# A change to a kernel

A Trainium2 kernel in Tile. Each change is traced through the code before it is run; then its result is given, and at the end why.

## The inputs

From the reference program:

~~~python
kernel_name = 'mk_perceiver_d2_seqx_r4_c8f04e'
~~~

The reference program's inputs, by name, type and shape:

~~~text
x: float32 [2, 256, 256]
ctx_1024: float32 [2, 4096, 256]
mask_1x1xSxS2_ik0: int32 [1, 1, 256, 4096]
L0_attn_W_DQ: float32 [256, 32]
L0_attn_b_DQ: float32 [32]
L0_attn_W_UQ: float32 [32, 1024]
L0_attn_b_UQ: float32 [1024]
L0_attn_W_DKV: float32 [256, 32]
L0_attn_b_DKV: float32 [32]
L0_attn_W_UK: float32 [32, 1024]
L0_attn_b_UK: float32 [1024]
L0_attn_W_UV: float32 [32, 1024]
L0_attn_b_UV: float32 [1024]
L0_attn_W_QR: float32 [32, 256]
L0_attn_b_QR: float32 [256]
L0_attn_W_KR: float32 [256, 32]
L0_attn_b_KR: float32 [32]
L0_attn_W_O: float32 [1024, 256]
L0_attn_b_O: float32 [256]
L0_ffn_gate_w: float32 [8, 256]
L0_ffn_we_gate: float32 [8, 256, 688]
L0_ffn_we_up: float32 [8, 256, 688]
L0_ffn_we_down: float32 [8, 688, 256]
L0_ffn_sw_gate: float32 [256, 688]
L0_ffn_sw_up: float32 [256, 688]
L0_ffn_sw_down: float32 [688, 256]
L1_xattn_w_out: float32 [256, 256]
L1_xattn_b_out: float32 [256]
L1_attn_Wq: float32 [256, 256]
L1_attn_bq: float32 [256]
L1_attn_Wk: float32 [256, 256]
L1_attn_bk: float32 [256]
L1_attn_Wv: float32 [256, 256]
L1_attn_bv: float32 [256]
L1_ffn_sim_matrix: float32 [256, 16]
L1_ffn_gates: float32 [16]
L1_ffn_q_proj: float32 [16, 256, 64]
L1_ffn_k_proj: float32 [16, 256, 64]
L1_ffn_v_proj: float32 [16, 256, 64]
L1_ffn_o_proj: float32 [16, 64, 256]
~~~

## The kernel

This version passes the check below. Parts that the changes do not touch are left out, as marked.

~~~python
import math
from contextlib import ExitStack
import concourse.bass as bass
import concourse.tile as tile
from concourse import mybir
from concourse.masks import make_identity
from concourse._compat import with_exitstack
F32 = mybir.dt.float32
BF16 = mybir.dt.bfloat16
I32 = mybir.dt.int32
AF = mybir.ActivationFunctionType
ALU = mybir.AluOpType
AX = mybir.AxisListType
PSUM = bass.MemoryType.PSUM
P = 128
B, S, D = 2, 256, 256
NT = 4
S2 = 4096
NKC = S2 // P
NEG = -1e20
@with_exitstack
def tile_perceiver(ctx: ExitStack, tc: tile.TileContext, t):
    nc = tc.nc
    def pool(es, name, bufs, space=None):
        kw = {} if space is None else {"space": space}
        return es.enter_context(tc.tile_pool(name=name, bufs=bufs, **kw))
# ... lines 27 to 30 left out
    def evac(out, in_):
        turn[0] ^= 1
        if turn[0]:
            nc.vector.tensor_copy(out, in_)
        else:
            nc.scalar.copy(out, in_)
    def bcast(ap, n):
        return ap.unsqueeze(len(ap.shape)).to_broadcast(list(ap.shape) + [n])
    x = cst.tile([P, NT, D], F32, name="x")
    xn = cst.tile([P, NT, D], F32, name="xn")
    xnT = cst.tile([P, 2, NT * P], F32, name="xnT")
    nc.sync.dma_start(x, t["x"].rearrange("b (q p) d -> p (b q) d", p=P))
    V = big.tile([P, B * NKC, 16 * 17 + 16], F32, name="V")
# ... lines 44 to 47 left out
    ident = cst.tile([P, P], F32, name="ident")
    make_identity(nc, ident)
    identb = cst.tile([P, P], BF16, name="identb")
    nc.vector.tensor_copy(identb, ident)
    eps = cst.tile([P, 1], F32, name="eps")
    nc.gpsimd.memset(eps, 1e-5)
    ones = cst.tile([P, P], F32, name="ones")
    nc.gpsimd.memset(ones, 1.0)
    upper = cst.tile([P, P], F32, name="upper")
# ... lines 57 to 60 left out
    falling = cst.tile([P, 16], F32, name="falling")
    nc.gpsimd.iota(falling, pattern=[[-1, 16]], base=16, channel_multiplier=0, allow_small_or_imprecise_dtypes=True)
    stack = cst.tile([P, 32], F32, name="stack")
    for g in range(4):
        nc.gpsimd.tensor_copy(stack[32 * g : 32 * g + 32, :], ident[32 * g : 32 * g + 32, 32 * g : 32 * g + 32])
    mvc = cst.tile([P, NT, 2], F32, name="mvc")
    mvd = cst.tile([P, NT, 2], F32, name="mvd")
    gw = cst.tile([P, 2, 8], F32, name="gw")
    ready = cst.tile([P, 1], F32, name="ready")
    def get_ready(func):
        tc.keep_in_program_order(nc.scalar.activation(ready, eps, func))
    def layernorm_stats(mv, sm, tt):
        st = sm.tile([P, 6], F32, name="st", bufs=2)
        nc.vector.bn_stats(st, x[:, tt, :])
        nc.vector.bn_aggr(mv[:, tt, :], st)
    def layernorm_T(es, tag, scale_rows=None, mv=None, then=None, between=None, turn=None):
        sm = pool(es, f"ln_{tag}", 1)
        pt, name = turn or (pool(es, f"lnp_{tag}", 2, PSUM), "ps_t")
        if mv is None:
            mv = sm.tile([P, NT, 2], F32, name="mv")
            for tt in range(NT):
                layernorm_stats(mv, sm, tt)
        rstd = sm.tile([P, NT], F32, name="rstd")
        rooted = nc.scalar.activation(rstd, mv[:, :, 1], AF.Sqrt, bias=eps)
        if then is not None:
            get_ready(then)
        nc.vector.reciprocal(rstd, rstd)
        if scale_rows is not None:
            nc.vector.tensor_mul(
                rstd.rearrange("p (b q) -> p b q", q=2), rstd.rearrange("p (b q) -> p b q", q=2),
                scale_rows.unsqueeze(1).to_broadcast([P, 2, 2]),
            )
        for tt in range(NT):
            nc.vector.tensor_scalar(
                xn[:, tt, :], x[:, tt, :], mv[:, tt, 0:1], rstd[:, tt : tt + 1],
                op0=ALU.subtract, op1=ALU.mult,
            )
        if between is not None:
            between()
        transpose_tokens(pt, xnT, xn, name)
        return rooted
    def transpose_tokens(pt, dst, src, name="ps_t"):
        for k in range(2):
            ps = pt.tile([P, NT * P], F32, name=name)
            for tt in range(NT):
                nc.tensor.transpose(
                    ps[:, tt * P : (tt + 1) * P], src[:, tt, k * P : (k + 1) * P], ident
                )
            evac(dst[:, k, :], ps)
    def chosen_two(sm, vals, n, tag, far):
        rank = falling[:, 0:n].unsqueeze(1).to_broadcast([P, NT, n])
        top = sm.tile([P, NT], F32, name=f"top{tag}")
        both = sm.tile([P, 2, NT, n], F32, name=f"sel{tag}")
        sel = [both[:, i] for i in range(2)]
        rest = sm.tile([P, NT, n], F32, name=f"rest{tag}")
        for i, v in enumerate((vals, rest)):
            s = sel[i]
            nc.vector.reduce_max(top, v, axis=AX.X)
            nc.vector.tensor_tensor(s, v, bcast(top, n), ALU.is_equal)
            nc.vector.tensor_tensor(s, s, rank, ALU.mult)
            nc.vector.reduce_max(top, s, axis=AX.X)
            nc.vector.tensor_tensor(s, s, bcast(top, n), ALU.is_equal)
            if i == 0:
                nc.vector.scalar_tensor_tensor(rest, s, -far, vals, op0=ALU.mult, op1=ALU.add)
        return both
    maskN = big.tile([P, 2, S2], BF16, name="maskN")
    maskA = big.tile([P, 8, S], BF16, name="maskA")
    maskM = big.tile([P, 24, S], I32, name="maskM")
    anyq = big.tile([P, 2], F32, name="anyq")
    anyb = big.tile([P, S], BF16, name="anyb")
    def step_tiles(s):
        return (2 - 2 * (s % 2), 3 - 2 * (s % 2)), s // 2
    added_tiles = sorted(step_tiles(s)[0][0] * 8 + 2 * step_tiles(s)[1] for s in (1, 3, 5, 7))
    by_vector = [step_tiles(6)[0][0] * 8 + 2 * step_tiles(6)[1]]
    ADDED = {kt: 2 * n for n, kt in enumerate(added_tiles)}
    KEPT = {kt: 2 * n for n, kt in enumerate(k for k in range(0, NKC, 2) if k not in ADDED)}
    TILES, ALWAYS = 15, 9
    dr = pool(ctx, "dram", 1, bass.MemoryType.DRAM)
    xnd = dr.tile([NT * P, D], F32, name="xnd")
    eod = dr.tile([TILES * P, D], F32, name="eod")
    onesd = dr.tile([8, P], F32, name="onesd")
    zerosd = dr.tile([4, 64], F32, name="zerosd")
    maxd = dr.tile([32, S], F32, name="maxd")
    nc.scalar.dma_start(onesd, ones[0:8, :])
    pad = cst.tile([P, 2, 32], F32, name="pad")
# ... lines 146 to 149 left out
    with ExitStack() as es:
# ... lines 151 to 153 left out
        FB = 1024
        def load_ctx(e, fb):
            ct = ctp.tile([P, 2, FB], F32, name="ct")
            nc.sync.dma_start(
                ct, t["ctxT"][e].rearrange("(k p) f -> p k f", p=P)[:, :, fb * FB : (fb + 1) * FB]
            )
            n0 = e * NKC + fb * (FB // P)
            cn = ctp.tile([P, FB // P, D], F32, name="cn")
            nc.sync.dma_start(
                cn,
                t["ctx"][e, fb * FB : (fb + 1) * FB, :].rearrange("(n p) d -> p n d", p=P),
# ... lines 165 to 172 left out
        pp = pool(es, "ph", 3, PSUM)
        pa = pool(es, "pacc", 2, PSUM)
        w1 = wm.tile([P, 2, 2, 97], F32, name="w1")
        nc.vector.memset(w1, 0.0)
        b1 = wm.tile([97, 2], F32, name="b1")
        nc.vector.memset(b1, 0.0)
        for j, at, n in ((0, 0, "DQ"), (0, 64, "DQ"), (1, 0, "DKV"), (1, 64, "KR")):
# ... lines 180 to 186 left out
        wO = wt.tile([P, 8, D], F32, name="wO")
        nc.gpsimd.dma_start(wO, t["L0_attn_W_O"].rearrange("(h p) c -> p h c", p=P))
        wup = wt.tile([33, 3, 1024], F32, name="wup")
        for j, n in enumerate(("UQ", "UK", "UV")):
            nc.gpsimd.dma_start(wup[0:32, j, :], t[f"L0_attn_W_{n}"])
            nc.gpsimd.dma_start(wup[32:33, j, :], t[f"L0_attn_b_{n}"].unsqueeze(0))
        wqr = wt.tile([33, 256], F32, name="wqr")
        nc.gpsimd.dma_start(wqr[0:32, :], t["L0_attn_W_QR"])
        nc.gpsimd.dma_start(wqr[32:33, :], t["L0_attn_b_QR"].unsqueeze(0))
        up = wt.tile([P, 3, 8, 64], F32, name="up")
# ... lines 197 to 201 left out
        M = wm.tile([96, 8, 64], F32, name="M")
        nc.vector.memset(M, 0.0)
        N4 = wm.tile([P, 2, D], F32, name="N4")
        bO = wm.tile([P, D], F32, name="bO")
        nc.gpsimd.dma_start(bO, t["L0_attn_b_O"].partition_broadcast(P))
        with nc.allow_non_contiguous_dma(reason="small"):
            nc.gpsimd.dma_start(gw, t["gate_wT"].rearrange("(k p) e -> p k e", p=P))
        def factor(j):
            pv = pp.tile([P, 2, D], F32, name="ph").rearrange("p a b -> p (a b)").rearrange("p (h c) -> p h c", c=64)
            for h in range(8):
                nc.tensor.transpose(pv[:, h, 0:33], wup[:, j, h * P : (h + 1) * P], ident[0:33, 0:33])
            nc.scalar.copy(up[:, j, :, 0:33], pv[:, :, 0:33])
        def mla_weights():
            for j in range(1, 3):
                factor(j)
            pm = pp.tile([P, 2, D], F32, name="ph")
# ... lines 218 to 229 left out
            pn = pp.tile([P, 2, D], F32, name="ph")
# ... lines 231 to 237 left out
        def mla_bias():
            pb = pp.tile([P, 2, D], F32, name="ph")
# ... lines 240 to 245 left out
            rows = ctp.tile([P, 2, FB], F32, name="ct")[:, 0, 0:D]
            nc.scalar.copy(rows, pb[:, 0, :])
            pb = pp.tile([P, 2, D], F32, name="ph")
            nc.tensor.matmul(pb[:, 0, :], lhsT=ones, rhs=rows, start=True, stop=True)
            nc.vector.tensor_add(bO, pb[:, 0, :], bO)
        anyp = mp.tile([P, 2, 8], F32, name="anyp")
        def mask_part(i, pp):
            if i < 16:
                qb, c = i // 8, i % 8
                mi = mp.tile([P, 512], I32, name="mi", bufs=2)
                nc.scalar.dma_start(mi, t["mask"][0, 0, qb * P : (qb + 1) * P, c * 512 : (c + 1) * 512])
                dst = maskN[:, qb, c * 512 : (c + 1) * 512]
                nc.vector.tensor_scalar(dst, mi, 0.0, NEG, op0=ALU.is_equal, op1=ALU.mult)
                nc.vector.reduce_max(anyp[:, qb, c : c + 1], dst, axis=AX.X)
            elif i == 16:
                nc.vector.reduce_max(anyq, anyp, axis=AX.X)
                nc.vector.tensor_scalar(anyq, anyq, NEG / 2, None, op0=ALU.is_gt)
                rows = mp.tile([P, 2, P], F32, name="anyrows")
                nc.vector.tensor_copy(rows, bcast(anyq, P))
                pq = pp.tile([P, 2, D], F32, name="ph")
# ... lines 266 to 271 left out
            else:
                kt = 2 * (i - 17)
                mi = mp.tile([P, 512], I32, name="mi", bufs=2)
                v = mi.rearrange("p (n q) -> p n q", q=S)
                nc.scalar.dma_start(v, t["maskT"][kt * P : (kt + 2) * P, :].rearrange("(n p) q -> p n q", p=P))
                rows = anyb.unsqueeze(1).to_broadcast([P, 2, S])
                if kt in ADDED:
                    dst = maskA[:, ADDED[kt] : ADDED[kt] + 2, :]
                    nc.vector.scalar_tensor_tensor(dst, v, 0.0, rows, op0=ALU.is_equal, op1=ALU.mult)
                    nc.vector.tensor_scalar(dst, dst, NEG, None, op0=ALU.mult)
                else:
                    dst = maskM[:, KEPT[kt] : KEPT[kt] + 2, :]
                    nc.vector.scalar_tensor_tensor(dst, v, 0.0, rows, op0=ALU.is_equal, op1=ALU.mult)
                    nc.vector.tensor_scalar(dst, dst, -1.0, 1.0, op0=ALU.mult, op1=ALU.add)
        def columns(s):
            return 17 + min(16, max(0, (3 * (s - 20) + 1) // 2))
        pairs = [(e, fc) for e in range(B) for fc in range(0, NKC, 2)]
        acc = {}
        def second(e, fc, g, cn):
            for j in range(2):
                for qb in range(2):
                    nc.tensor.matmul(
# ... lines 294 to 296 left out
                        start=(fc + j == 0),
                        stop=(fc + j == NKC - 1),
                    )
            if fc + 2 == NKC:
                for qb in range(2):
                    xs = x[:, e * 2 + qb, :]
                    nc.vector.tensor_add(xs, acc[e][qb], xs)
        waiting = None
        for e, fc in pairs:
            fb = fc // 8
            if fc % 8 == 0:
                nxt = (e, fb + 1) if fb + 1 < 4 else (e + 1, 0)
                if nxt[0] < B:
                    cts[nxt] = load_ctx(*nxt)
            if fc == 0:
                acc[e] = [pa.tile([P, D], F32, name=f"acc{qb}") for qb in range(2)]
            ct, cn = cts[(e, fb)]
            ph = pp.tile([P, 2, D], F32, name="ph")
# ... lines 315 to 321 left out
            g = gp.tile([P, 2, D], F32, name="g")
# ... lines 323 to 326 left out
            s = e * 16 + fc // 2
            with tc.issue_after(gelu.ins):
                for i in (s,) if s < 16 else (16,) if s == 19 else range(columns(s), columns(s + 1)):
                    mask_part(i, pp)
        second(*waiting)
        get_ready(AF.Sqrt)
        factor(0)
        layernorm_T(es, "b", then=AF.Exp, between=mla_weights, turn=(pp, "ph"))
        mla_bias()
    with ExitStack() as es:
# ... lines 337 to 342 left out
        scale = 1.0 / math.sqrt(128 + 32)
        cq = wk.tile([P, NT * P], F32, name="cq")
        ck_ = wk.tile([P, NT * P], F32, name="ck_")
        nc.gpsimd.memset(cq[96:128, :], 0.0)
        for j, (dst, m) in enumerate(((ck_, 96), (cq, 97))):
            jj = 1 - j
            pc = p_sc.tile([P, 512], F32, name="sc")
# ... lines 350 to 354 left out
        ckv = wk.tile([P, NT, 32], F32, name="ckv")
        G = wk.tile([P, 4, NT * P], F32, name="G")
        def keys_of(p):
            pg = p_sc.tile([P, 512], F32, name="sc")
            for j in range(2):
                nc.tensor.matmul(
                    pg[64 * j : 64 * j + 64, :], lhsT=M[:, 2 * p + j, :], rhs=ck_[0:96, :], start=True, stop=True
                )
            nc.vector.tensor_scalar_mul(G[:, p, :], pg, scale)
        def tokens_of_latents():
            pk = p_j.tile([P, D], F32, name="pj")[:, 0:P].rearrange("p (n c) -> p n c", c=32)
            for tt in range(NT):
                nc.tensor.transpose(pk[:, tt, :], ck_[0:32, tt * P : (tt + 1) * P], ident[0:32, 0:32])
            nc.vector.tensor_copy(ckv, pk)
        def scores(b, p):
            scs = [p_sc.tile([P, 2, S], F32, name="sc") for _ in range(2)]
# ... lines 371 to 378 left out
            for j in range(2):
                sc = scs[j]
                mx = wk2.tile([P, 2], F32, name="mx", bufs=4)
                nc.vector.tensor_reduce(mx, sc, axis=AX.X, op=ALU.max, negate=True)
                pr = wk2.tile([P, 2, S], F32, name="pr", bufs=6)
                den = wk2.tile([P, 2], F32, name="den", bufs=4)
# ... lines 385 to 393 left out
        uT = wk.tile([P, B, 2, S], F32, name="uT")
        def turned_probs(prs):
            prTs = []
            for j in range(2):
                pT = p_t.tile([P, 2, S], F32, name="pT")
# ... lines 399 to 403 left out
                prT = wk2.tile([P, 2, S], F32, name="prT", bufs=8)
# ... lines 405 to 407 left out
        def values(b, grp, prTs):
            pu = p_u.tile([P, S], F32, name="pu")
            for kb in range(2):
                for j in (3, 0, 1, 2):
                    nc.tensor.matmul(
                        pu[32 * j : 32 * j + 32, :], lhsT=ckv[:, 2 * b + kb, :], rhs=prTs[j][:, kb, :],
                        start=(kb == 0), stop=(kb == 1),
                    )
            nc.vector.tensor_copy(uT[:, b, grp, :], pu)
        def project_out(b):
            for qb in range(2):
                tt = b * 2 + qb
                px = p_j.tile([P, D], F32, name="pj")
                for grp in range(2):
                    nc.tensor.matmul(
                        px, lhsT=uT[:, b, grp, qb * P : (qb + 1) * P], rhs=N4[:, grp, :],
                        start=(grp == 0), stop=(grp == 1),
                    )
                nc.vector.tensor_add(x[:, tt, :], px, x[:, tt, :])
                layernorm_stats(mvc, wk, tt)
# ... lines 428 to 432 left out
        def finish_pair(b, p, prs):
            prTs, turned = turned_probs(prs)
            four.extend(prTs)
            if p % 2:
                with tc.issue_after(turned.ins):
                    values(b, p // 2, four)
                four.clear()
                if p == 3:
                    project_out(b)
# ... lines 442 to 454 left out
    with ExitStack() as es:
        wp = pool(es, "moe_w", 2)
        DF = 688
        NC6 = 6
        size = [P] * 5 + [DF - 5 * P]
        def load_expert(e, into=None):
# ... lines 461 to 466 left out
            wg, wu, wd = into or (
                wp.tile([P, 2, DF], F32, name="wg"), wp.tile([P, 2, DF], F32, name="wu"),
                wp.tile([P, NC6, D], F32, name="wd"),
# ... lines 470 to 479 left out
        sm = pool(es, "moe_s", 1)
# ... lines 481 to 483 left out
        steps = sm.tile([P, 4], F32, name="steps")
        nc.gpsimd.iota(steps, pattern=[[P, 4]], base=0, channel_multiplier=0, allow_small_or_imprecise_dtypes=True)
        place = sm.tile([P, P], F32, name="place")
        nc.gpsimd.iota(place, pattern=[[1, P]], base=1, channel_multiplier=0, allow_small_or_imprecise_dtypes=True)
        tiles = sm.tile([P, TILES], F32, name="tiles")
        nc.gpsimd.iota(tiles, pattern=[[1, TILES]], base=0, channel_multiplier=0, allow_small_or_imprecise_dtypes=True)
        token = sm.tile([P, NT], F32, name="token")
        nc.gpsimd.iota(token, pattern=[[P, NT]], base=0, channel_multiplier=1, allow_small_or_imprecise_dtypes=True)
        upto = sm.tile([P, 8, 8], F32, name="upto")
# ... lines 493 to 496 left out
        def token_tile(tt):
            return [xnT[:, k, tt * P : (tt + 1) * P] for k in range(2)]
        def up(xT, w):
            wg, wu, _ = w
            ga = ps.tile([P, 512], F32, name="ga")
            gb = ps.tile([P, 512], F32, name="gb")
            ua = ps.tile([P, 512], F32, name="ua")
# ... lines 504 to 506 left out
            h = hp.tile([P, DF], F32, name="h")
# ... lines 508 to 513 left out
        def turned(h):
            pT = ps.tile([P, 8, P], F32, name="pT")
            for c in range(NC6):
                m = size[c]
                nc.tensor.transpose(pT[0:m, c, :], h[:, c * P : c * P + m], ident)
            hT = hp.tile([P, NC6, P], F32, name="hT")
            nc.scalar.copy(hT[:, 0:4, :], pT[:, 0:4, :])
            nc.vector.tensor_copy(hT[:, 4, :], pT[:, 4, :])
            turned_last[0] = nc.vector.tensor_copy(hT[0 : size[5], 5, :], pT[0 : size[5], 5, :])
            return hT
        def down(hT, w):
            py = ps.tile([P, D], F32, name="py")
            for c in range(NC6):
                m = size[c]
                nc.tensor.matmul(py, lhsT=hT[0:m, c, :], rhs=w[2][0:m, c, :], start=(c == 0), stop=(c == NC6 - 1))
            return py
        def gathered(j, xg=None):
            xg = hp.tile([P, D], F32, name="xg") if xg is None else xg
            nc.gpsimd.indirect_dma_start(
                out=xg, out_offset=None, in_=xnd,
                in_offset=bass.IndirectOffsetOnAxis(ap=slot_token[:, j : j + 1], axis=0),
            )
            return xg
        def slot_tile(xg):
            px = ps2.tile([P, D], F32, name="px")
            for k in range(2):
                nc.tensor.transpose(px[:, k * P : (k + 1) * P], xg[:, k * P : (k + 1) * P], ident)
            xT = hp.tile([P, 2, P], F32, name="xT")
            nc.vector.tensor_copy(xT, px.rearrange("p (k q) -> p k q", k=2))
            return [xT[:, k, :] for k in range(2)]
        def keep(j, py):
            eo = hp.tile([P, D], F32, name="eo")
            nc.scalar.copy(eo, py)
            nc.scalar.dma_start(eod[j * P : (j + 1) * P, :], eo)
        def add_shared(tt, py):
            nc.vector.tensor_add(x[:, tt, :], py, x[:, tt, :])
        pl = ps2.tile([P, D], F32, name="px")[:, 0 : NT * 8].rearrange("p (n e) -> p n e", e=8)
# ... lines 551 to 556 left out
        prob = sm.tile([P, NT, 8], F32, name="prob")
        red = sm.tile([P, NT], F32, name="red")
# ... lines 559 to 564 left out
        two = chosen_two(sm, prob, 8, "moe", 4.0)
        chosen = sm.tile([P, NT, 8], F32, name="chosen")
# ... lines 567 to 569 left out
        pc = ps2.tile([P, D], F32, name="px")[:, 0:64].rearrange("p (a n e) -> p a n e", a=2, e=8)
# ... lines 571 to 573 left out
        before = sm.tile([P, NT + 1, 8], F32, name="before")
# ... lines 575 to 577 left out
        more = sm.tile([P, 8, 4], F32, name="more")
# ... lines 579 to 581 left out
        count = sm.tile([P, 8], F32, name="count")
        nc.vector.reduce_sum(count, more, axis=AX.X)
        sums = sm.tile([P, 8, 8], F32, name="sums")
        nc.vector.tensor_tensor(sums, upto, count.unsqueeze(1).to_broadcast([P, 8, 8]), ALU.mult)
        end = sm.tile([P, 8], F32, name="end")
        nc.vector.reduce_sum(end, sums, axis=AX.X)
        past = sm.tile([1, TILES, 8], F32, name="past")
# ... lines 589 to 591 left out
        which = sm.tile([1, TILES + 1], F32, name="which")
# ... lines 593 to 595 left out
        whichi = sm.tile([1, TILES + 1], I32, name="whichi")
        nc.vector.tensor_copy(whichi, which)
        rank = sm.tile([P, NT, 8], F32, name="rank")
        nc.vector.tensor_add(rank, pc[:, 1], before[:, 0:NT, :])
        part = sm.tile([P, 2, NT, 8], F32, name="part")
        nc.vector.tensor_tensor(part, two, rank.unsqueeze(1).to_broadcast([P, 2, NT, 8]), ALU.mult)
        rk = sm.tile([P, 2, NT], F32, name="rk")
# ... lines 603 to 607 left out
        tl = sm.tile([P, 2, NT], F32, name="tl")
        nc.vector.reduce_sum(tl, part, axis=AX.X)
        over = sm.tile([P, 2, NT, 3], F32, name="over")
# ... lines 611 to 613 left out
        dv = sm.tile([P, 2, NT], F32, name="dv")
# ... lines 615 to 617 left out
        inplace = sm.tile([P, 2, NT, P], F32, name="inplace")
        intile = sm.tile([P, 2, NT, TILES], F32, name="intile")
# ... lines 620 to 628 left out
        pt = ps2.tile([P, D], F32, name="px")[:, 0:TILES]
# ... lines 630 to 635 left out
        slot_token = sm.tile([P, TILES], I32, name="slot_token")
        nc.vector.tensor_copy(slot_token, pt)
        nc.vector.scalar_tensor_tensor(tl, tl, float(P), rk, op0=ALU.mult, op1=ALU.add)
        slot = sm.tile([P, 2, NT], I32, name="slot")
        nc.vector.tensor_scalar_add(slot, tl, -1.0)
        def expert_of(j):
            return nc.values_load(
                whichi[0:1, j : j + 1], engines=[mybir.EngineType.SP], min_val=0, max_val=7,
                skip_runtime_bounds_check_because="a sum of eight comparisons, at most seven by the minimum",
            )
# ... lines 646 to 656 left out
        def rest(j):
            with tc.If(n_tiles > j):
                load_expert(expert_of(j), shared)
                xg = hp.tile([P, D], F32, name="xgr", bufs=1)
                xT = slot_tile(gathered(j, xg))
                keep(j, down(turned(up(xT, shared)), shared))
                if j + 1 < TILES:
                    rest(j + 1)
# ... lines 665 to 671 left out
        G = {}
        for n, u in enumerate(work):
# ... lines 674 to 702 left out
            if u == ("e", 3):
                nc.vector.tensor_tensor(part, two, prob.unsqueeze(1).to_broadcast([P, 2, NT, 8]), ALU.mult)
                cw = sm.tile([P, 2, NT], F32, name="cw")
# ... lines 706 to 710 left out
            if u == ("e", ALWAYS - 1):
                for tt in range(NT):
                    for i in range(2):
                        G[tt, i] = hp.tile([P, D], F32, name="G", bufs=8)
# ... lines 715 to 719 left out
    wh = last.enter_context(tc.tile_pool(name="ha_w", bufs=1, side="right"))
    wq = wh.tile([P, 3, 2, D], F32, name="wq")
    bq = wh.tile([P, 3, 2], F32, name="bq")
    dft = wh.tile([P, 2, D], F32, name="dft")
    gates = wh.tile([P, 16], F32, name="gates")
    sig = wh.tile([P, 16], F32, name="sig")
    with ExitStack() as es:
        kp = pool(es, "xk", 1)
        sm = pool(es, "xa", 2)
        wk = pool(es, "xa1", 1)
        UNITS = [(b, h) for b in range(B) for h in range(16)]
        KEYS = 5
        kbuf = []
        for i in range(KEYS):
            kbuf.append(kp.tile([P, 1024], F32, name=f"keys{i}"))
        def load_keys(u):
            if u >= len(UNITS):
                return
            b, h = UNITS[u]
            for g in range(4):
                nc.sync.dma_start(
                    kbuf[u % KEYS][32 * g : 32 * g + 16, :],
                    t["ctxT"][b, 16 * h : 16 * h + 16, g * 1024 : (g + 1) * 1024],
                )
        def set_ones(i, queues):
            for g in range(4):
                queues[g % len(queues)].dma_start(
                    kbuf[i][32 * g + 16 : 32 * g + 32, :],
                    onesd.rearrange("a b -> (a b)").unsqueeze(0).to_broadcast([16, 1024]),
                )
# ... lines 750 to 752 left out
        wo = wk.tile([P, 2, D], F32, name="wo")
        nc.sync.dma_start(wo, t["w_outT"].rearrange("(k p) c -> p k c", p=P))
        bo = wk.tile([P, D], F32, name="bo")
        nc.gpsimd.dma_start(bo, t["L1_xattn_b_out"].partition_broadcast(P))
        QN = 5
        q0 = wk.tile([P, QN, S], F32, name="q0")
# ... lines 759 to 785 left out
        p_e = pool(es, "xa_e", 3, PSUM)
        p_a = pool(es, "xa_a", 1, PSUM)
        pa = p_a.tile([P, S], F32, name="pav")
        ao = xn
        LEAD = 12
        mxs = {}
        nc.vector.tensor_copy(pad[:, :, 0:16], xn[:, 0:2, 0:16])
        pt = p_e.tile([P, 512], F32, name="pe")[:, 0:S]
# ... lines 794 to 800 left out
        def max_mms(i):
            u, s = divmod(i, 8)
            b, h = UNITS[u]
            qb, c, gp = s // 4, (s // 2) % 2, s % 2
            if s == 3:
                load_keys(u + 2)
                load_queries(u + 2, (nc.sync,))
            if s == 0:
                mxs[u] = sm.tile([P, 2, 4], F32, name="mx", bufs=3)
            pm = p_s.tile([P, 2, 512], F32, name="pm")
            for j in range(2):
                g = 2 * gp + j
                nc.tensor.matmul(
                    pm[:, j, :], lhsT=q0[32 * g : 32 * g + 32, u % QN, qb * P : (qb + 1) * P],
                    rhs=kbuf[u % KEYS][32 * g : 32 * g + 32, c * 512 : (c + 1) * 512], start=True, stop=True,
                )
            junk = sm.tile([P, 2, 512], F32, name="junk", bufs=1)
            view = maskN[:, qb, :].rearrange("p (g c k) -> p g c k", g=4, c=2)[:, 2 * gp : 2 * gp + 2, c, :]
            nc.vector.tensor_tensor_reduce(
                out=junk, in0=pm, in1=view, scale=1.0, scalar=-3.0e38, op0=ALU.add, op1=ALU.max,
                accum_out=mxs[u][:, qb, s % 4 : s % 4 + 1],
            )
        def reduce_max_of(u):
            last_max = nc.vector.tensor_reduce(mneg[:, :, 0], mxs.pop(u), axis=AX.X, op=ALU.max, negate=True)
            rows = sm.tile([P, 2, 32], F32, name="mrows")
            nc.vector.transpose(rows.rearrange("p t i -> p (t i)"), mneg.rearrange("p t i -> p (t i)"))
            nc.sync.dma_start(maxd[u].rearrange("(t n i) -> n t i", t=2, n=4), rows[0:P:32])
            nc.sync.dma_start(q0[16:P:32, u % QN, :], maxd[u].unsqueeze(0).to_broadcast([4, S]))
            return last_max
        mneg = wk.tile([P, 2, 32], F32, name="mneg")
        nc.vector.memset(mneg, 0.0)
        av4 = wk.tile([P, 4, S], F32, name="av4")
        def finish(u):
            nc.scalar.copy(av4[:, u % 4, :], pa)
        def combine_four(u):
            pt = p_e.tile([P, 512], F32, name="pe")[:, 0:S]
            for n in range(4):
                nc.tensor.matmul(pt[32 * n : 32 * n + 32, :], lhsT=stack, rhs=av4[:, n, :], start=True, stop=True)
            avs = sm.tile([P, S], F32, name="avs")
            nc.scalar.copy(avs, pt)
            return avs
        def divide_four(u, avs):
            b, h = UNITS[u - 3]
            pt = p_e.tile([P, 512], F32, name="pe")[:, 0:S]
            for qb in range(2):
                nc.tensor.transpose(pt[:, qb * P : (qb + 1) * P], avs[:, qb * P : (qb + 1) * P], ident)
            ptv = pt.rearrange("p (t n w) -> p t n w", t=2, n=4)
            den = sm.tile([P, 2, 4], F32, name="den4")
            nc.vector.reciprocal(den, ptv[:, :, :, 16])
            return nc.vector.tensor_tensor(
                ao[:, 2 * b : 2 * b + 2, 16 * h : 16 * h + 64].rearrange("p t (n w) -> p t n w", w=16),
                ptv[:, :, :, 0:16], bcast(den, 16), ALU.mult,
            )
        def combine(u):
            b, h = UNITS[u]
            av = av4[:, u % 4, :]
            pt = p_e.tile([P, 512], F32, name="pe")
# ... lines 858 to 862 left out
            den = sm.tile([P, 2], F32, name="den")
            nc.vector.reciprocal(den, ptv[:, :, 16:17].rearrange("p t w -> p (t w)"))
            return nc.vector.tensor_tensor(
                ao[:, 2 * b : 2 * b + 2, 16 * h : 16 * h + 16], ptv[:, :, 0:16], bcast(den, 16), ALU.mult
            )
        held = []
        later = []
        done = summed = divided = None
        n_steps = 8 * len(UNITS)
        for T in range(-LEAD, n_steps + 4):
            i = T + LEAD
            tiles = []
            if 0 <= T < n_steps:
                u, s = divmod(T, 8)
                b, h = UNITS[u]
                gs, tp = step_tiles(s)
                for g in gs:
                    pe = p_e.tile([P, 512], F32, name="pe")
                    kt = g * 8 + 2 * tp
                    added = kt in ADDED
                    if added:
                        nc.tensor.matmul(
                            pe, lhsT=identb, rhs=maskA[:, ADDED[kt] : ADDED[kt] + 2, :].rearrange("p j q -> p (j q)"),
                            start=True, stop=False,
                        )
                    tiles.append((g, kt, pe, added))
            if i < n_steps:
                max_mms(i)
            for kt, e in later:
                mul = nc.vector.scalar_tensor_tensor(
                    e, e, 3.0e38, maskM[:, KEPT[kt] : KEPT[kt] + 2, :], op0=ALU.min, op1=ALU.mult
                )
                if divided is not None:
                    tc.add_manual_dep(
                        mul.ins, divided.ins.name,
                        mybir.DependencyInfo(mybir.DependencyClass.NoSync, mybir.DependencyReason.DATA),
                        reason="order",
                    )
            later = []
            if tiles:
                for j in range(2):
                    for g, kt, pe, added in tiles:
                        k0 = (2 * tp + j) * P
                        nc.tensor.matmul(
                            pe[:, j * S : (j + 1) * S], lhsT=kbuf[u % KEYS][32 * g : 32 * g + 32, k0 : k0 + P],
                            rhs=q0[32 * g : 32 * g + 32, u % QN, :], start=not added, stop=(j == 1 or not added),
                        )
                now = []
                for g, kt, pe, added in tiles:
                    e = sm.tile([P, 2, S], F32, name="e", bufs=10)
                    nc.scalar.activation(e.rearrange("p j q -> p (j q)"), pe, AF.Exp, scale=1.0 / 16.0)
                    if not added:
                        if kt in by_vector or (i >= n_steps and g == gs[0]):
                            later.append((kt, e))
                        else:
                            ei = e.bitcast(I32)
                            nc.gpsimd.tensor_tensor(ei, ei, maskM[:, KEPT[kt] : KEPT[kt] + 2, :], ALU.mult)
                    now.append((kt, e))
                if T == n_steps - 1:
                    tc.keep_in_program_order(nc.scalar.activation(sig, gates, AF.Exp, scale=-1.0))
                    nc.vector.tensor_scalar_add(sig, sig, 1.0)
                    nc.vector.reciprocal(sig, sig)
                    get_ready(AF.Sqrt)
            if summed is not None:
                divided = divide_four(*summed)
                summed = None
            if done is not None and done >= len(UNITS) - 4:
                divided = combine(done)
            elif done is not None and done % 4 == 3:
                summed = (done, combine_four(done))
            done = None
            if len(held) == 3 or (held and not tiles):
                hu, hs, ht = held.pop(0)
                hb, hh = UNITS[hu]
                for j in range(2):
                    for m, (kt, e) in enumerate(ht):
                        n = 2 * j + m
                        nc.tensor.matmul(
                            pa[32 * n : 32 * n + 32, :], lhsT=V[:, hb * NKC + kt + j, 17 * hh : 17 * hh + 32],
                            rhs=e[:, j, :], start=(hs == 0), stop=(hs == 7),
                        )
                if hs == 7:
                    finish(hu)
                    done = hu
            if tiles:
                held.append((u, s, now))
            if i % 8 == 7 and i < n_steps:
                last_max = reduce_max_of(i // 8)
                if i == 7:
                    with tc.issue_after(last_max.ins):
                        for tt in range(NT):
                            nc.vector.tensor_add(x[:, tt, :], x[:, tt, :], bo)
        wqe = wh.tile([P, 3, 2, D], F32, name="wqe")
        wqf = wqe.rearrange("p j m d -> p (j m d)")
        for n0 in (0, 8):
            pm = p_s.tile([P, 2, 512], F32, name="pm")
# ... lines 959 to 965 left out
            nc.vector.tensor_copy(wqf[:, n0 * P : n1 * P], pmf[:, 0 : (n1 - n0) * P])
        if done is not None:
            combine(done)
        transpose_tokens(p_s, xnT, ao, "pm")
        for tt in range(NT):
            po = p_e.tile([P, D], F32, name="pe")
# ... lines 972 to 978 left out
    mvf = wl.tile([P, NT, 2], F32, name="mvf")
    WD = wl.tile([P, 3, 2, D], F32, name="WD")
    bD = wl.tile([P, 3, D], F32, name="bD")
    nc.gpsimd.memset(bD, 0.0)
    with ExitStack() as es:
        p_w = pool(es, "ha_w", 3, PSUM)
        for j in (1, 2, 0):
            pw = p_w.tile([P, 512], F32, name="pw")
# ... lines 987 to 993 left out
        for j in (1, 2, 0):
            pw = p_w.tile([P, 512], F32, name="pw")
# ... lines 996 to 1000 left out
    with ExitStack() as es:
        wk = pool(es, "ha", 1)
        wk2 = pool(es, "ha2", 2)
        idft = wk.tile([P, 2, D], F32, name="idft")
        nc.sync.dma_start(idft, t["idft"].rearrange("(k p) e -> p k e", p=P))
        sim = wl.tile([P, 2, 16], F32, name="sim")
        with nc.allow_non_contiguous_dma(reason="small"):
            nc.sync.dma_start(sim, t["L1_ffn_sim_matrix"].rearrange("(k p) e -> p k e", p=P))
        proj = wl.tile([P, 3, 2, 1024], F32, name="proj")
# ... lines 1010 to 1015 left out
        oproj = wl.tile([P, 8, D], F32, name="oproj")
# ... lines 1017 to 1021 left out
        NR = D // 2 + 1
        def spectrum(j, b):
            pf = ps.tile([P, 2, D], F32, name="pf")
            for tb in range(2):
                tt = 2 * b + tb
                for k in range(2):
                    nc.tensor.matmul(
                        pf[:, tb, :], lhsT=xnT[:, k, tt * P : (tt + 1) * P], rhs=WD[:, j, k, :],
                        start=(k == 0), stop=False,
                    )
                nc.tensor.matmul(pf[:, tb, :], lhsT=ones, rhs=bD[:, j, :], start=False, stop=True)
            return pf
        def magnitudes(eng, sq, tag):
            n = sq.shape[1]
            eng.tensor_tensor(sq[:, :, 1 : NR - 1], sq[:, :, 1 : NR - 1], sq[:, :, NR:D], ALU.add)
            mag = wk2.tile([P, n, NR], F32, name=f"mag{tag}")
            nc.scalar.activation(mag, sq[:, :, 0:NR], AF.Sqrt)
            return mag
        def product_real(out, tmp, a, b_, conj):
            nc.vector.tensor_mul(out[:, :, 0:NR], a[:, :, 0:NR], b_[:, :, 0:NR])
            nc.vector.tensor_mul(tmp, a[:, :, NR:D], b_[:, :, NR:D])
            orr = out[:, :, 1 : NR - 1]
            nc.vector.tensor_tensor(orr, orr, tmp, ALU.add if conj else ALU.subtract)
        def product_imag(out, tmp, a, b_, conj):
            oi = out[:, :, NR:D]
            nc.vector.tensor_mul(oi, a[:, :, NR:D], b_[:, :, 1 : NR - 1])
            nc.vector.tensor_mul(tmp, a[:, :, 1 : NR - 1], b_[:, :, NR:D])
            nc.vector.tensor_tensor(oi, oi, tmp, ALU.subtract if conj else ALU.add)
        xks = {}
        def keys_values(b, fk, fv):
            eng = nc.gpsimd if b else nc.vector
            ks = wk2.tile([P, 2, D], F32, name="ks")
            nc.scalar.copy(ks, fk)
            sq = wk2.tile([P, 4, D], F32, name="sqkv")
            nc.scalar.activation(sq[:, 0:2, :], fk, AF.Square)
            nc.scalar.activation(sq[:, 2:4, :], fv, AF.Square)
            xk = wk2.tile([P, 2, D], F32, name="xk")
            tmp = wk2.tile([P, 2, NR - 2], F32, name="tmp")
            product_real(xk, tmp, fv, ks, False)
            mag = magnitudes(eng, sq, "kv")
            tmp = wk2.tile([P, 2, NR - 2], F32, name="tmp")
# ... lines 1063 to 1070 left out
        def query_magnitudes(fq):
            sq = wk2.tile([P, 2, D], F32, name="sqq")
            nc.scalar.activation(sq, fq, AF.Square)
            mag = magnitudes(nc.gpsimd, sq, "q")
            nc.gpsimd.tensor_scalar_add(mag, mag, 1e-8)
            return mag
        def query_units(fq, mag):
            qn = wk2.tile([P, 2, D], F32, name="qn")
            nc.vector.reciprocal(mag, mag)
            nc.vector.tensor_mul(qn[:, :, 0:NR], fq[:, :, 0:NR], mag)
            nc.vector.tensor_mul(qn[:, :, NR:D], fq[:, :, NR:D], mag[:, :, 1 : NR - 1])
            return qn
        def running_sum(b):
            pc = ps2.tile([P, 2, D], F32, name="pc")
            nc.tensor.matmul(pc[:, 0, :], lhsT=upper, rhs=xks[b][:, 0, :], start=True, stop=True)
            nc.tensor.matmul(pc[:, 1, :], lhsT=ones, rhs=xks[b][:, 0, :], start=True, stop=False)
            nc.tensor.matmul(pc[:, 1, :], lhsT=upper, rhs=xks[b][:, 1, :], start=False, stop=True)
            return pc
        def back(b, pc, qn):
            z = wk2.tile([P, 2, D], F32, name="z")
            tmp = wk2.tile([P, 2, NR - 2], F32, name="tmp")
            product_real(z, tmp, pc, qn, True)
            tmp = wk2.tile([P, 2, NR - 2], F32, name="tmp")
            product_imag(z, tmp, pc, qn, True)
            pt = ps.tile([P, 2, S], F32, name="pf")
# ... lines 1096 to 1098 left out
            zT = wk2.tile([P, 2, S], F32, name="zT")
            nc.scalar.copy(zT, pt)
            po = ps.tile([P, 2, D], F32, name="pf")
# ... lines 1102 to 1121 left out
        sims = wl.tile([P, 2, 16], F32, name="sims")
# ... lines 1123 to 1126 left out
        pg = ps.tile([P, 2, D], F32, name="pf")
        for k in range(2):
            nc.tensor.matmul(pg[:, 0, 0:16], lhsT=ones, rhs=sims[:, k, :], start=(k == 0), stop=(k == 1))
        rs = wl.tile([P, 16], F32, name="rs")
# ... lines 1131 to 1135 left out
    with ExitStack() as es:
# ... lines 1137 to 1141 left out
        pa = pool(es, "me_a", 4, PSUM)
        E = 16
        sq = wk2.tile([P, D], F32, name="sq2")
        rn = wk.tile([P, NT], F32, name="rn")
# ... lines 1146 to 1148 left out
        early = wk.tile([P, 1], F32, name="early")
# ... lines 1150 to 1152 left out
        select = wk.tile([E, E, 64], F32, name="select")
        nc.gpsimd.tensor_copy(select, bcast(ident[0:E, 0:E], 64))
        selectf = select.rearrange("e f d -> e (f d)")
        causal = wk.tile([P, 2, S], F32, name="causal")
# ... lines 1157 to 1161 left out
        pg = pa.tile([P, 2, S], F32, name="pa")
# ... lines 1163 to 1168 left out
        lg = wk.tile([P, NT, E], F32, name="lg")
# ... lines 1170 to 1173 left out
        rw = wk.tile([P, NT, E], F32, name="rw")
        nc.vector.tensor_scalar_max(rw, lg, 0.0)
        red = wk.tile([P, NT], F32, name="red2")
# ... lines 1177 to 1179 left out
        two = chosen_two(wk, lg, E, "me", 1e4)
        sel = two[:, 0]
        nc.vector.tensor_add(sel, two[:, 0], two[:, 1])
        mask = wk.tile([P, NT, E], F32, name="mask")
        nc.vector.tensor_scalar(mask, lg, 0.0, None, op0=ALU.is_gt)
        none = wk.tile([P, NT], F32, name="none")
# ... lines 1186 to 1193 left out
        qkv = wk.tile([P, NT, 4, 64], F32, name="qkv")
        def project(tt, j):
            pp = pb.tile([P, 1024], F32, name="pp")
# ... lines 1197 to 1202 left out
            pw = wk2.tile([P, 1024], F32, name="pw", bufs=3)
# ... lines 1204 to 1215 left out
        def attention(b):
            tts = (2 * b, 2 * b + 1)
            pt = pa.tile([P, 2, S], F32, name="pa")
# ... lines 1219 to 1221 left out
            qkT = wk2.tile([64, 2, S], F32, name="qkT")
            nc.scalar.copy(qkT, pt[0:64])
            yield
            psc = pa.tile([P, 2, S], F32, name="pa")
# ... lines 1226 to 1229 left out
            sc = wk2.tile([P, 2, S], F32, name="sc2")
            mx = wk2.tile([P, 2], F32, name="mx2")
# ... lines 1232 to 1237 left out
            pr = wk2.tile([P, 2, S], F32, name="pr2")
            den = wk2.tile([P, 2], F32, name="den2")
# ... lines 1240 to 1246 left out
            pt = pa.tile([P, 2, S], F32, name="pa")
            for n, tt in enumerate(tts):
                nc.tensor.transpose(pt[0:E, 0, n * P : (n + 1) * P], rw[:, tt, :], ident)
            rwT = wk2.tile([E, S], F32, name="rwT")
            nc.scalar.copy(rwT, pt[0:E, 0, :])
            R = wk2.tile([P, 8, S], F32, name="R")
            for h in range(2):
                pR = pb.tile([P, 1024], F32, name="pp")
# ... lines 1255 to 1262 left out
            pt = pa.tile([P, 2, S], F32, name="pa")
# ... lines 1264 to 1266 left out
            prT = wk2.tile([P, 3 * P], F32, name="prT2")
            nc.scalar.copy(prT, pt.rearrange("p a b -> p (a b)")[:, 0 : 3 * P])
            yield
            pv = pa.tile([P, 2, S], F32, name="pa")
# ... lines 1271 to 1274 left out
            at = wk2.tile([P, S], F32, name="at")
# ... lines 1276 to 1281 left out
            po = pa.tile([P, 2, D], F32, name="pa")
# ... lines 1283 to 1303 left out
_AS_THEY_COME = [
# ... lines 1305 to 1311 left out
def _spectra():
    import numpy as np
    k, n = np.arange(D // 2 + 1), np.arange(D)
    angle = 2.0 * np.pi * np.outer(n, k) / D
    twice = np.where((k == 0) | (k == D // 2), 1.0, 2.0)
    dft = np.concatenate([np.cos(angle), -np.sin(angle[:, 1:-1])], axis=1)
    idft = np.concatenate([np.cos(angle) * twice, -2.0 * np.sin(angle[:, 1:-1])], axis=1).T / D
    return np.ascontiguousarray(dft.astype(np.float32)), np.ascontiguousarray(idft.astype(np.float32))
def kernel(**inputs):
# ... lines 1321 to 1335 left out
    for n, a in laid.items():
        a = np.ascontiguousarray(a)
        arrays[f"in_{n}"] = a
        t[n] = nc.dram_tensor(f"in_{n}", a.shape, mybir.dt.from_np(a.dtype), kind="ExternalInput").ap()
    t["out"] = nc.dram_tensor("out_0", (B, S, D), F32, kind="ExternalOutput").ap()
# ... lines 1341 to 1345 left out
~~~

## The check

Each version is built for the chip and then run in the instruction-level simulator with its race detector on. The run must end, and the outputs must be finite and agree with the reference within bounds. A version can fail by a data race, a semaphore race, a deadlock, NaN or inf, wrong values, a read of memory that it has not written, or a refusal by the build. The simulator fills memory that was never written with NaN and refuses most reads of bytes that still belong to an earlier tile. Tile gives a tile its slot at its first write; tiles of one tag take their slots in the order in which the code first writes them, while other ready work may be reordered; a deadlock over slots is found when the kernel is built.

## Change 1, to the kernel above

~~~diff
--- before.py
+++ after.py
@@ -128,12 +128,14 @@
     maskM = big.tile([P, 24, S], I32, name="maskM")
     anyq = big.tile([P, 2], F32, name="anyq")
     anyb = big.tile([P, S], BF16, name="anyb")
-    def step_tiles(s):
-        return (2 - 2 * (s % 2), 3 - 2 * (s % 2)), s // 2
-    added_tiles = sorted(step_tiles(s)[0][0] * 8 + 2 * step_tiles(s)[1] for s in (1, 3, 5, 7))
-    by_vector = [step_tiles(6)[0][0] * 8 + 2 * step_tiles(6)[1]]
-    ADDED = {kt: 2 * n for n, kt in enumerate(added_tiles)}
-    KEPT = {kt: 2 * n for n, kt in enumerate(k for k in range(0, NKC, 2) if k not in ADDED)}
+    def first_bank(s):
+        return 16 * (1 - s % 2) + 2 * (s // 2), 16 * (1 - s % 2) + 2 * (s // 2) + 1
+    def second_bank(s):
+        return 8 + s, 24 + s
+    BANKS = [first_bank(s) for s in range(8)] + [second_bank(s) for s in range(8)]
+    by_vector = [first_bank(s)[0] for s in (2, 6)]
+    ADDED = {first_bank(s)[0]: 2 * n for n, s in enumerate((1, 3, 5, 7))}
+    KEPT = {kt: 2 * n for n, kt in enumerate(b[0] for b in BANKS if b[0] not in ADDED)}
     TILES, ALWAYS = 15, 9
     dr = pool(ctx, "dram", 1, bass.MemoryType.DRAM)
     xnd = dr.tile([NT * P, D], F32, name="xnd")
@@ -270,10 +272,10 @@
                     nc.vector.tensor_scalar_mul(maskN[:, qb, :], maskN[:, qb, :], anyq[:, qb : qb + 1])
                 nc.vector.tensor_copy(anyb, pq[:, 0, :])
             else:
-                kt = 2 * (i - 17)
+                kt, k1 = BANKS[i - 17]
                 mi = mp.tile([P, 512], I32, name="mi", bufs=2)
                 v = mi.rearrange("p (n q) -> p n q", q=S)
-                nc.scalar.dma_start(v, t["maskT"][kt * P : (kt + 2) * P, :].rearrange("(n p) q -> p n q", p=P))
+                nc.scalar.dma_start(v, t["maskT"].rearrange("(n p) q -> p n q", p=P)[:, kt : k1 + 1 : k1 - kt, :])
                 rows = anyb.unsqueeze(1).to_broadcast([P, 2, S])
                 if kt in ADDED:
                     dst = maskA[:, ADDED[kt] : ADDED[kt] + 2, :]
@@ -867,25 +869,47 @@
             )
         held = []
         later = []
+        EB = 10
         done = summed = divided = None
         n_steps = 8 * len(UNITS)
+        def behind(later_one, one):
+            tc.add_manual_dep(
+                later_one.ins, one.ins.name,
+                mybir.DependencyInfo(mybir.DependencyClass.Sync, mybir.DependencyReason.DATA), reason="bank",
+            )
+        def energies(u, pe, kt, j, added):
+            g, k0 = kt // 8, kt % 8 * P
+            return nc.tensor.matmul(
+                pe[:, j * S : (j + 1) * S], lhsT=kbuf[u % KEYS][32 * g : 32 * g + 32, k0 : k0 + P],
+                rhs=q0[32 * g : 32 * g + 32, u % QN, :], start=not added, stop=(j == 1 or not added),
+            )
+        def exponentials(pe, bank, added, on_vector):
+            kt = bank[0]
+            e = sm.tile([P, 2, S], F32, name="e", bufs=EB)
+            nc.scalar.activation(e.rearrange("p j q -> p (j q)"), pe, AF.Exp, scale=1.0 / 16.0)
+            if not added:
+                if on_vector:
+                    later.append((kt, e))
+                else:
+                    ei = e.bitcast(I32)
+                    nc.gpsimd.tensor_tensor(ei, ei, maskM[:, KEPT[kt] : KEPT[kt] + 2, :], ALU.mult)
+            return bank, e
+        open_bank = None
         for T in range(-LEAD, n_steps + 4):
             i = T + LEAD
-            tiles = []
-            if 0 <= T < n_steps:
+            tiles = 0 <= T < n_steps
+            if tiles:
                 u, s = divmod(T, 8)
                 b, h = UNITS[u]
-                gs, tp = step_tiles(s)
-                for g in gs:
-                    pe = p_e.tile([P, 512], F32, name="pe")
-                    kt = g * 8 + 2 * tp
-                    added = kt in ADDED
-                    if added:
-                        nc.tensor.matmul(
-                            pe, lhsT=identb, rhs=maskA[:, ADDED[kt] : ADDED[kt] + 2, :].rearrange("p j q -> p (j q)"),
-                            start=True, stop=False,
-                        )
-                    tiles.append((g, kt, pe, added))
+                bank = first_bank(s)
+                pe = p_e.tile([P, 512], F32, name="pe")
+                added = bank[0] in ADDED
+                if added:
+                    nc.tensor.matmul(
+                        pe, lhsT=identb,
+                        rhs=maskA[:, ADDED[bank[0]] : ADDED[bank[0]] + 2, :].rearrange("p j q -> p (j q)"),
+                        start=True, stop=False,
+                    )
             if i < n_steps:
                 max_mms(i)
             for kt, e in later:
@@ -900,24 +924,23 @@
                     )
             later = []
             if tiles:
-                for j in range(2):
-                    for g, kt, pe, added in tiles:
-                        k0 = (2 * tp + j) * P
-                        nc.tensor.matmul(
-                            pe[:, j * S : (j + 1) * S], lhsT=kbuf[u % KEYS][32 * g : 32 * g + 32, k0 : k0 + P],
-                            rhs=q0[32 * g : 32 * g + 32, u % QN, :], start=not added, stop=(j == 1 or not added),
-                        )
-                now = []
-                for g, kt, pe, added in tiles:
-                    e = sm.tile([P, 2, S], F32, name="e", bufs=10)
-                    nc.scalar.activation(e.rearrange("p j q -> p (j q)"), pe, AF.Exp, scale=1.0 / 16.0)
-                    if not added:
-                        if kt in by_vector or (i >= n_steps and g == gs[0]):
-                            later.append((kt, e))
-                        else:
-                            ei = e.bitcast(I32)
-                            nc.gpsimd.tensor_tensor(ei, ei, maskM[:, KEPT[kt] : KEPT[kt] + 2, :], ALU.mult)
-                    now.append((kt, e))
+                energies(u, pe, bank[0], 0, added)
+            if open_bank is not None:
+                ou, os, ope, onow, before = open_bank
+                half = os % 2
+                after = energies(ou, ope, second_bank(os)[half], half, False)
+                behind(after, before)
+                onow.append(exponentials(ope, second_bank(os), False, False))
+                open_bank = None
+            if tiles:
+                energies(u, pe, bank[1], 1, added)
+                ope = p_e.tile([P, 512], F32, name="pe")
+                half = 1 - s % 2
+                first_half = energies(u, ope, second_bank(s)[half], half, False)
+                before = nc.sync.nop()
+                behind(before, first_half)
+                now = [exponentials(pe, bank, added, bank[0] in by_vector or i >= n_steps)]
+                open_bank = (u, s, ope, now, before)
                 if T == n_steps - 1:
                     tc.keep_in_program_order(nc.scalar.activation(sig, gates, AF.Exp, scale=-1.0))
                     nc.vector.tensor_scalar_add(sig, sig, 1.0)
@@ -935,10 +958,10 @@
                 hu, hs, ht = held.pop(0)
                 hb, hh = UNITS[hu]
                 for j in range(2):
-                    for m, (kt, e) in enumerate(ht):
+                    for m, (bank, e) in enumerate(ht):
                         n = 2 * j + m
                         nc.tensor.matmul(
-                            pa[32 * n : 32 * n + 32, :], lhsT=V[:, hb * NKC + kt + j, 17 * hh : 17 * hh + 32],
+                            pa[32 * n : 32 * n + 32, :], lhsT=V[:, hb * NKC + bank[j], 17 * hh : 17 * hh + 32],
                             rhs=e[:, j, :], start=(hs == 0), stop=(hs == 7),
                         )
                 if hs == 7:
~~~

### Trace

1. The diff, hunk by hunk.
- Hunk 1: `step_tiles` gives way to `first_bank`, `second_bank`, `BANKS`; `by_vector`, `ADDED`, `KEPT` are rebuilt; they index `maskA` (8 rows) and `maskM` (24 rows).
- Hunk 2: `mask_part` takes `kt, k1` from `BANKS` and loads a stepped slice of `maskT` into `mi`.
- Hunk 3: new helpers `behind`, `energies`, `exponentials`; `EB = 10` for tag `e`; one `pe` tile of `p_e` (bufs 3, PSUM) at the loop head.
- Hunk 4: a second `pe` tile, `ope`, is written half in step T and half in step T+1; `nc.sync.nop()` with two manual Sync edges joins the halves.
- Hunk 5: the `pa` matmuls read `V` at `bank[j]`.

2. Coverage of key tiles. `first_bank`: s=0 (16,17), 1 (0,1), 2 (18,19), 3 (2,3), 4 (20,21), 5 (4,5), 6 (22,23), 7 (6,7). `second_bank`: (8,24) to (15,31). Together these are tiles 0 to 31, once each. `ADDED` = {0:0, 2:2, 4:4, 6:6}, rows 0 to 7 of `maskA`. `KEPT` has 16,18,20,22,8,...,15: twelve keys, rows 0 to 23 of `maskM`. Both fit exactly.

3. Mask load. `columns(20)` = 17 and the cap is 17+16 = 33, so i-17 runs 0 to 15, the length of `BANKS`. For (16,17) the slice is 16:18:1; for (8,24) it is 8:25:16, tiles 8 and 24; for (15,31) it is 15:32:16, inside 32. Row j of the mask is tile `bank[j]`. The step is on the DRAM side, with a contiguous last dimension of 256. `by_vector` = [18, 22], both in `KEPT`, so the lookup in the `later` loop succeeds for them.

4. Halves of `ope`. In step s, `half = 1 - s % 2`; the next step uses `half = os % 2`, the complement. s=0: first tile 24 into columns 256:512 (g=3), then tile 8 into 0:256 (g=1). s=1: first tile 9 (g=1) into 0:256, then tile 25 (g=3). s=7: tile 15, then 31. All 512 columns are written before the Exp reads them, and column block j holds `second_bank[j]`, matching mask row j and `V[... + bank[j]]`. `k0 = kt % 8 * P`, `g = kt // 8` gives key g·1024 + k0, which is kt·128. The second half uses `ou`, so the buffers at a unit boundary are the right ones. Are they reloaded too early? `load_keys(u + 2)` at i=8v+3 runs at T=8v-9 and overwrites the buffer of unit v-3, last read at T=8(v-3)+8 = 8v-16. It comes seven steps after.

5. Written-bits. Both halves have `added=False`, so `start=True, stop=True`. The Trainium skill, page "PSUM — Partial Sum Buffer", states that a first matmul clears bits, not data, so the first half survives the second start. For `pe` with `added`, the three matmuls and their flags are unchanged, and nothing else starts in that bank between them, since `ope` is another live tile.

6. Bank collision in `ope`. The halves come from different row tiles (g=1 and g=3) and write one bank over all 128 partitions. The same page states that different row tiles may not access one bank at once and that software must synchronise them; queue order does not cover this pair. The order offered is `behind(before, first_half)` then `behind(after, before)`. The first edge makes the nop on the sync engine depend, as a Sync edge, on the matmul's completion. The second makes `after` wait for the nop. Is the nop's signal early? That page warns that a trailing nop does not signal completion of earlier work on its own engine. Here the nop sits on another engine and holds its own wait on the matmul's increment, so its signal follows the completed write. The argument order matches the existing `add_manual_dep(mul.ins, divided.ins.name, ...)`, later instruction first. The printed lines do not show how the builder schedules a bare nop or how the race detector follows it.

7. The `pe` bank. Its two `energies` share g (0 or 2). The `identb` matmul uses all rows and is followed by a g=0 tile, as before. A question: is `max_mms` still between them? For i < 256 it is; for T from 244 it was already absent, but there `energies(u, pe, bank[0], 0, added)` directly followed the mask matmul in the old order too, as `gs[0]` came first. The neighbours on TensorE do not change for that pair.

8. Slots of tag `pe`, three of them. Order of first writes: pe_T, ope_T, then any `pt` of `divide_four`, `combine` or `combine_four`, then pe_(T+1). T=0: pe_0, ope_0. T=1: pe_1 takes the third slot; `after` and the Exp finish ope_0; ope_1 needs a slot, and pe_0 was released by its Exp in step 0. A middle trip with an extra tile: `finish(0)` runs when step 7 is popped; `held` reaches 3 after T=2, so step k is popped at T=k+3, T=10 for k=7. For u=3, `done` is set at T=34 and `combine_four` runs at T=35: live tiles are ope_35 (open) and `pt`, with pe_35 released by an Exp already traced. pe_36 then needs a slot: pe_35's is free after its Exp. T=36 adds the `pt` of `divide_four`, freed by VectorE work in the same step. Only one tile outlives its step, so at most ope_(T-1) and pe_T, pe_T and ope_T, or ope_T and `pt`, are held against later code. No cycle forms. Part of `combine` is left out.

9. Slots of tag `e`, ten. Step T allocates e for ope_(T-1) and for pe_T before the pop. Live then: steps T-3, T-2, T-1 with two each, plus one: 7 of 10.

10. `held` and `later`. `onow` is the list stored in `held`; it gains its second entry at T+1, before the pop at T+3. Last trips: T=255 opens a bank; T=256 has `tiles` false, runs `later` for tile... s=7 is `added`, so `later` is empty there; it closes ope_255, and pops step 253; T=257, 258 pop 254, 255. All have two entries. `later` entries from step T are multiplied at T+1, before the pop. `later = []` rebinds the variable that `exponentials` reads through its closure, so appends reach the current list. `pa` strips n=0 to 3 still get eight accumulations each, and every strip is summed by `stack`.

11. Sync queue. Each nop joins the queue that issues `load_keys`, the `maxd` store and the `q0` reload. Could a cycle form? `after` at T+1 waits for nop_T, which waits for `first_half` of T, earlier on TensorE. Sync DMAs traced before nop_T depend on VectorE and TensorE work traced before them. `reduce_max_of` at the end of step T is traced after nop_T and depends on `max_mms` of step T. Every edge points forward in program order, and the scheduler knows both manual edges.

12. Weighing. Indices, masks, slots and flags agree. The riskiest new access is the second half-write of `ope` from another row tile into the same bank; `behind(before, first_half)` with `behind(after, before)` closes it. Remaining doubt lies in the handling of the nop, which would show as a bank conflict or a refusal. The forecast is a pass.

Verdict before the run: it passes the check (chance of passing: 62 in 100).

### Result

The version passed the check.

## Why change 1 passed

A near version failed with a data race:

~~~text
PsumBankConflict: PSUM bank conflict (core 0): PE WRITE(pe_2758) and the earlier PE WRITE(pe_2758) both use PSUM bank 5, partitions 0-31, and nothing orders them: the earlier instruction is PE instruction #837 and engine PE is only synchronized with PE instructions through #831. PSUM collision: two Tensor Engine matmuls from different row tiles (stationary operands at SBUF partitions 96 and 32, tiling mode 32x128) write the same PSUM bank quadrant (partitions 0-127 and 0-127) without ordering. The PE array runs different row tiles of one tiling mode concurrently; on trn2 this is NRT error 1004 (PSUM_COLLISION) at 4 or more fp32 columns per matmul and silently wrong sums at 1-2 columns.
[cut]
~~~

From that version to this one:

~~~diff
--- before.py
+++ after.py
@@ -873,7 +873,12 @@
         done = summed = divided = None
         n_steps = 8 * len(UNITS)
+        def behind(later_one, one):
+            tc.add_manual_dep(
+                later_one.ins, one.ins.name,
+                mybir.DependencyInfo(mybir.DependencyClass.Sync, mybir.DependencyReason.DATA), reason="bank",
+            )
         def energies(u, pe, kt, j, added):
             g, k0 = kt // 8, kt % 8 * P
-            nc.tensor.matmul(
+            return nc.tensor.matmul(
                 pe[:, j * S : (j + 1) * S], lhsT=kbuf[u % KEYS][32 * g : 32 * g + 32, k0 : k0 + P],
                 rhs=q0[32 * g : 32 * g + 32, u % QN, :], start=not added, stop=(j == 1 or not added),
@@ -922,7 +927,8 @@
                 energies(u, pe, bank[0], 0, added)
             if open_bank is not None:
-                ou, os, ope, onow = open_bank
+                ou, os, ope, onow, before = open_bank
                 half = os % 2
-                energies(ou, ope, second_bank(os)[half], half, False)
+                after = energies(ou, ope, second_bank(os)[half], half, False)
+                behind(after, before)
                 onow.append(exponentials(ope, second_bank(os), False, False))
                 open_bank = None
@@ -931,7 +937,9 @@
                 ope = p_e.tile([P, 512], F32, name="pe")
                 half = 1 - s % 2
-                energies(u, ope, second_bank(s)[half], half, False)
+                first_half = energies(u, ope, second_bank(s)[half], half, False)
+                before = nc.sync.nop()
+                behind(before, first_half)
                 now = [exponentials(pe, bank, added, bank[0] in by_vector or i >= n_steps)]
-                open_bank = (u, s, ope, now)
+                open_bank = (u, s, ope, now, before)
                 if T == n_steps - 1:
                     tc.keep_in_program_order(nc.scalar.activation(sig, gates, AF.Exp, scale=-1.0))
~~~

The weak place is `ope`, one PSUM tile whose two halves come from different row tiles: `second_bank(s)` = (8+s, 24+s) gives g=1 and g=3, stationary operands at partitions 32 and 96, both writing partitions 0-127 of one bank. The Trainium skill, page "PSUM — Partial Sum Buffer", states the rule: different row tiles may not access one bank at once, and software must synchronise them. The message agrees, and names partitions 96 and 32, so the pair in `pe_2758` is `first_half` and `after`: the `energies` of a first bank use partitions 0 or 64 only, and the edges that removed the error join just those two. The message gives no source lines.

In the earlier kernel each g had its own `pe` tile, so the two score matmuls of a bank (there not yet named `energies`) shared a row tile. The near version kept only queue order between the halves and raised `PsumBankConflict`. This version adds `behind(before, first_half)` and `behind(after, before)` through `nc.sync.nop()`: the nop waits on the first matmul, and the second matmul waits on the nop. With these edges the race detector reported nothing.

The same page warns that a nop trailing a matmul on its own queue is no completion signal; this nop is on another engine with a Sync edge on the matmul. Behaviour on the chip: not run.

The trace in hindsight. The forecast was right. Step 6 decided it: it found the g=1 and g=3 writes into `ope` and the two `behind` edges; the near version's message confirms that risk. Step 7's clause "The neighbours on TensorE do not change for that pair" holds for the mask matmul and the first `energies`, with only `max_mms` between them, but it says nothing of what stands between the two `energies`. In the old order, at odd s, the g=1 matmul into the other tile stood between the two g=0 writes of `pe`; now the second half of `ope`, g=1, stands there, and the first write still follows the mask matmul, so nothing follows from it, but step 7 closed only on likeness to the old code. Step 8 rested partly on left-out lines of `combine`. The result settles the nop's handling by build and race detector, in the simulator only.

To carry over. When a change lets matmuls of one tiling mode with stationary operands at different start partitions write the same PSUM bank quadrant, list the row tile of each writer and look for a wait through another engine, as with the `nop` here, or an explicit drain between the earlier matmul and the later one; queue order on TensorE does not cover that pair.
